# A change to a kernel

A Trainium2 kernel in raw Bass. Each change is traced through the code before it is run; then its result is given, and at the end why.

## The inputs

From the reference program:

~~~python
kernel_name = 'mk_seq_preln_d2_jaxref_r4_d866c9'
~~~

The reference program's inputs, by name, type and shape:

~~~text
L0_attn_x: float32 [16, 512, 256]
L0_attn_w_qkv: float32 [256, 768]
L0_attn_b_qkv: float32 [768]
L0_attn_w_out: float32 [256, 256]
L0_attn_b_out: float32 [256]
L0_ffn_U1: float32 [256, 64]
L0_ffn_V1: float32 [64, 1024]
L0_ffn_b1: float32 [1024]
L0_ffn_U2: float32 [1024, 64]
L0_ffn_V2: float32 [64, 256]
L0_ffn_b2: float32 [256]
L1_attn_Wqkv: float32 [16, 48]
L1_attn_bqkv: float32 [48]
L1_attn_Wr: float32 [256, 256]
L1_attn_br: float32 [256]
L1_ffn_w_up: float32 [1024, 256]
L1_ffn_w_down: float32 [256, 1024]
~~~

## The kernel

This version passes the check below. Parts that the changes do not touch are left out, as marked.

~~~python
from contextlib import ExitStack
import numpy as np
import concourse.bass as bass
from concourse import mybir
F32 = mybir.dt.float32
BF16 = mybir.dt.bfloat16
ALU = mybir.AluOpType
ACT = mybir.ActivationFunctionType
AX_X = mybir.AxisListType.X
P = 128
Q_PARTS = (0, 0, 1, 0, 2, 1)
K_PARTS = (0, 1, 0, 2, 0, 1)
# ... lines 13 to 18 left out
B_COLS = 640 + 8 * 128
# ... lines 20 to 36 left out
        for part in range(3):
# ... lines 38 to 42 left out
    def wait_ge(self, sem, value):
        name = sem.name
        if value > self.passed.get(name, 0):
            self.e.wait_ge(sem, value)
            self.passed[name] = value
def semaphores(nc, ctx, stage, names):
    return {n: ctx.enter_context(nc.semaphore(f"{stage}_{n}")) for n in names.split()}
class Net:
    def __init__(self, nc, ctx, B, L, D):
        self.nc, self.B, self.L, self.D = nc, B, L, D
        self.T = L // P
        sb = lambda n, s, d=F32: ctx.enter_context(nc.sbuf_tensor(n, s, d))
# ... lines 55 to 63 left out
        self.banks = [ctx.enter_context(nc.psum_tensor(f"bank{i}", [P, 512], F32)) for i in range(8)]
# ... lines 65 to 94 left out
    for pair in range(2):
# ... lines 96 to 101 left out
UNITS = units_of_group()
N_UNITS = len(UNITS)
# ... lines 104 to 106 left out
ATTEND = ((3,), (2,), (1, 0))
BACK_LAG = 10
TURN_SLOT = 3
S_BUFS, INV_BUFS, PROB_BUFS = 11, 3, 13
# ... lines 111 to 117 left out
def attended_by(n):
    g, u = divmod(n, N_UNITS)
    part = max(k for k, blocks in enumerate(ATTEND) for _, ib, _ in UNITS[u] if ib in blocks)
# ... lines 121 to 146 left out
        half, at = divmod(n, HALF_UNITS)
# ... lines 148 to 155 left out
class AttentionWeights:
    def __init__(self, net, ctx, kind, args):
        self.net, self.kind, self.args = net, kind, args
        sb = lambda n, s: ctx.enter_context(net.nc.sbuf_tensor(f"{kind}_{n}", s, F32))
        D = net.D
# ... lines 161 to 171 left out
    def load(self, q):
        a, D = self.args, self.net.D
# ... lines 174 to 190 left out
def load_start(net, ctx, x_dram, cf_dram, cb_dram, weights):
    nc = net.nc
    net.x_loaded = [ctx.enter_context(nc.semaphore(f"x{b}_loaded")) for b in range(net.B)]
    s = semaphores(nc, ctx, "start", "const_b const_f")
    with nc.sbuf_tensor("stage_b", [P, B_COLS], F32) as stage, nc.Block() as block:
# ... lines 196 to 223 left out
    g, at = divmod(n - RATIO_GROUP, N_UNITS)
    return g if at == 0 and 0 <= g < groups else None
def ratio_row_at(n, rows):
    for step, at in enumerate(RATIO_ROW):
# ... lines 228 to 243 left out
def ratio_attention(net, w):
    nc, B, L, D, T = net.nc, net.B, net.L, net.D, net.T
    halves, total = 2 * B, 2 * B * HALF_UNITS
    post = ratio_post_uses(total)
    with ExitStack() as ctx:
        s = semaphores(nc, ctx, "ratio", RATIO_SEMS)
        sb = lambda n, sh, d=F32: ctx.enter_context(nc.sbuf_tensor(f"ratio_{n}", sh, d))
        qs = sb("q_stack", [P, 2, HALF, L], BF16)
        ks = sb("k_stack", [P, 2, HALF, L], BF16)
        xnT = sb("xn_T", [P, 2, L])
        xn = sb("xn", [P, 2, D])
# ... lines 255 to 268 left out
        sq = sb("squares", [P, 2, L])
# ... lines 270 to 276 left out
        den_bank, dot_banks, exp_banks, o_bank, prep_bank, post_bank = bk[0], bk[1:3], bk[3:5], bk[5], bk[6], bk[7]
        sides = "qk"
        gathered = lambda half: (s[f"gathered{half % 2}"], 16 * 14 * (half // 2 + 1))
        def pe(q):
            e = q.e
            def turn_x(b, pair):
                use = ratio_prep(b, f"x{pair}")
                q.wait_ge(s["xn"], 2 * b + pair + 1)
                q.wait_ge(s["prep_read"], use - 1)
                turn_blocks(e, prep_bank, lambda t: xn[:, t % 2, :], pair, net.ident).then_inc(s["prep_filled"])
# ... lines 287 to 349 left out
            def turn_row(b, pair):
                q.wait_ge(s["post_read"], post["turned", b, pair] - 1)
# ... lines 352 to 372 left out
            for n in range(total + 2 * HALF_UNITS):
# ... lines 374 to 390 left out
                g, part = divmod(n - BACK_LAG - N_UNITS, N_UNITS)
                if 0 <= g < total // N_UNITS and part < len(ATTEND):
# ... lines 393 to 395 left out
                    attend(e, g, part, o_bank, values_ones, prob).then_inc(s["attended"])
        def act(q):
            e = q.e
            def inverse_root(n):
                wd = width(UNITS[n % N_UNITS])
                to = inv[:, n % INV_BUFS, 0:wd]
                q.wait_ge(s["denoms"], n + 1)
                q.wait_ge(s["ratio"], n - INV_BUFS + 1)
                e.activation(to, den_bank[:, 0:wd], ACT.Ln, scale=-2.0, bias=net.eps_ratio[:, :]).then_inc(s["log_den"])
                q.wait_ge(s["log_den"], n + 1)
                e.activation(to, to, ACT.Exp, scale=-0.5).then_inc(s["inv_root"])
# ... lines 407 to 412 left out
            def root(b):
# ... lines 414 to 417 left out
                e.activation(net.rstd[:, cols], net.rstd[:, cols], ACT.Exp, scale=-0.5).then_inc(s["rstd"])
            def keep_x(b, pair):
                q.wait_ge(s["prep_filled"], ratio_prep(b, f"x{pair}"))
                e.activation(xnT[:, :, pair * 256:(pair + 1) * 256],
                             prep_bank[:, :].rearrange("p (c t) -> p c t", c=2), ACT.Copy).then_inc(s["prep_read"])
            def split(half, side):
# ... lines 424 to 428 left out
                e.activation(parts[:, side, 0, :], prep_bank[:, :], ACT.Identity, bias=bias).then_inc(s["hi"])
                q.wait_ge(s["prep_filled"], ratio_prep(b - 1, f"n{m}") if b else 0)
                e.activation(sq[:, side, :], prep_bank[:, :], ACT.Square, bias=bias).then_inc(s["squares"])
            def norm(half):
# ... lines 433 to 436 left out
                e.activation(n_parts[:, 0, :], prep_bank[0:64, :], ACT.Copy).then_inc(s["norm_hi"])
            def keep_row(b, pair):
                q.wait_ge(s["post_filled"], post["turned", b, pair])
                e.activation(oT[:, :, :], post_bank[:, :].rearrange("p (c t) -> p c t", c=2), ACT.Copy).then_inc(s["post_read"])
# ... lines 441 to 465 left out
        def dve(q):
            e = q.e
            def normal(b, pair):
                q.wait_ge(net.x_loaded[b], 16)
                q.wait_ge(s["rstd"], b + 1)
                q.wait_ge(s["bn_aggr"], b + 1)
                q.wait_ge(s["prep_filled"], ratio_prep(b, "x0") if pair else ratio_prep(b - 1, "x1") if b else 0)
                for tt in range(2):
                    t = b * T + 2 * pair + tt
                    i = e.tensor_scalar(xn[:, tt, :], net.x[:, t, :], net.mean_var[:, t, 0:1],
                                        net.rstd[:, t:t + 1], ALU.subtract, ALU.mult)
                i.then_inc(s["xn"])
            def split(half, side):
# ... lines 479 to 481 left out
                e.scalar_tensor_tensor(out=rest[:, :], in0=prep_bank[:, :], scalar=w.bias_qk[:, 2 * side + m:2 * side + m + 1],
                                       in1=parts[:, side, 0, :], op0=ALU.add, op1=ALU.subtract).then_inc(s["prep_read"])
# ... lines 484 to 486 left out
            def norm(half):
                q.wait_ge(s["norm_hi"], half + 1)
                q.wait_ge(s["norm_lo"], half)
                e.tensor_tensor(n_rest[:, :], prep_bank[0:64, :], n_parts[:, 0, :], ALU.subtract).then_inc(s["prep_read"])
# ... lines 491 to 505 left out
            def ratio(n):
# ... lines 507 to 510 left out
                e.tensor_tensor(scores[:, n % S_BUFS, 0:wd], dot_banks[n % 2][:, 0:wd], inv[:, n % INV_BUFS, 0:wd],
                                ALU.mult).then_inc(s["ratio"])
# ... lines 513 to 529 left out
            def finish_group(g):
# ... lines 531 to 538 left out
                if b:
                    q.wait_ge(s["post_filled"], post["turned", b - 1, 1])
                e.tensor_tensor(out, view[:, :, :, 0:HD], rec[:, :, :].unsqueeze(3).to_broadcast([P, T, GROUP, HD]),
                                ALU.mult).then_inc(s["post_read"])
            def add_row(b, pair):
# ... lines 544 to 546 left out
                e.tensor_tensor(xs, post_bank[:, :].rearrange("p (t d) -> p t d", t=2), xs, ALU.add).then_inc(s["post_read"])
# ... lines 548 to 565 left out
            for n in range(total + 2 * HALF_UNITS):
# ... lines 567 to 584 left out
                g, part = divmod(n - BACK_LAG - N_UNITS, N_UNITS)
                if 0 <= g < total // N_UNITS and part == len(ATTEND) - 1:
                    keep_group(g)
        def pool(q):
            e = q.e
            def split(half, side):
                q.wait_ge(s["mid"], 2 * half + side + 1)
                e.tensor_tensor(parts[:, side, 2, :], rest[:, :], parts[:, side, 1, :], ALU.subtract).then_inc(s["lo"])
            def norm(half):
                q.wait_ge(s["norm_mid"], half + 1)
                e.tensor_tensor(n_parts[:, 2, :], n_rest[:, :], n_parts[:, 1, :], ALU.subtract).then_inc(s["norm_lo"])
            def split_maxima(pair):
                ms = pair % M_BUFS
                part = lambda k: m_parts[:, ms, 8 * k:8 * k + 8]
                q.wait_ge(s["maxima"], (pair + 1) * PAIR_UNITS)
                e.tensor_scalar(neg[:, ms, :], mx[:, ms, :], -1.0, None, ALU.mult).then_inc(s["m_neg"])
# ... lines 601 to 605 left out
                e.tensor_copy(part(0), neg[:, ms, :]).then_inc(s["m_hi"])
                q.wait_ge(s["m_hi"], pair + 1)
                e.tensor_tensor(m_rest[:, :], neg[:, ms, :], part(0), ALU.subtract).then_inc(s["m_rest"])
                q.wait_ge(s["m_rest"], pair + 1)
                e.tensor_copy(part(1), m_rest[:, :]).then_inc(s["m_mid"])
                q.wait_ge(s["m_mid"], pair + 1)
                e.tensor_tensor(part(2), m_rest[:, :], part(1), ALU.subtract).then_inc(s["m_lo"])
# ... lines 613 to 623 left out
            for n in range(total + 2 * HALF_UNITS):
# ... lines 625 to 631 left out
                if step == 0:
                    q.wait_ge(w.sem, w.loaded)
                    q.wait_ge(s["xn"], 2 * b + 2)
                    e.tensor_tensor(net.xb(b), net.xb(b), w.bias_o[:, :].unsqueeze(1).to_broadcast([P, T, D]),
                                    ALU.add).then_inc(s["x_bias"])
        def sp(q):
            e = q.e
            def send_parts(half, side):
# ... lines 640 to 643 left out
                for part in range(3):
                    e.dma_start(part_dram[side][half % 2][part].rearrange("d h t -> h d t"),
                                parts[:, side, part, :]).then_inc(s[f"parts_{sides[side]}"], 16)
# ... lines 647 to 653 left out
            def gather_parts(half):
# ... lines 655 to 659 left out
                for stack, side, order in ((qs, 0, Q_PARTS), (ks, 1, K_PARTS)):
                    for strip, part in enumerate(order):
                        e.dma_start(stack[strip * HD:(strip + 1) * HD, st, :, :],
                                    part_dram[side][st][part]).then_inc(sem, 16)
# ... lines 664 to 710 left out
def zeroed_attention(net, w):
    nc, B, L, D, T = net.nc, net.B, net.L, net.D, net.T
    halves, total = 2 * B, 2 * B * HALF_UNITS
    post = post_uses(total)
    with ExitStack() as ctx:
        s = semaphores(nc, ctx, "zeroed", ZEROED_SEMS)
        sb = lambda n, sh, d=F32: ctx.enter_context(nc.sbuf_tensor(f"zeroed_{n}", sh, d))
        qs = sb("q_stack", [P, 2, HALF, L], BF16)
        ks = sb("k_stack", [P, 2, HALF, L], BF16)
        xnT = sb("xn_T", [P, 2, L])
        xn = sb("xn", [P, 2, D])
# ... lines 722 to 742 left out
        dot_banks, exp_banks, o_bank, prep_bank, post_bank = bk[0:3], bk[3:5], bk[5], bk[6], bk[7]
# ... lines 744 to 746 left out
        def pe(q):
            e = q.e
            def turn_x(b, pair):
                q.wait_ge(s["xn"], 2 * b + pair + 1)
                q.wait_ge(s["prep_read"], zeroed_prep(b, f"x{pair}") - 1)
                turn_blocks(e, prep_bank, lambda t: xn[:, t % 2, :], pair, net.ident).then_inc(s["prep_filled"])
            def project(half, side):
# ... lines 754 to 756 left out
                e.matmul(prep_bank[:, :], w.w_in[:, side, :], xnT[:, m, :], start=True, stop=True).then_inc(s["prep_filled"])
# ... lines 758 to 807 left out
            def turn_row(b, pair):
                q.wait_ge(s["o_tok"], 4 * b + 4)
                q.wait_ge(s["post_read"], post["turned", b, pair] - 1)
# ... lines 811 to 818 left out
            def prepare(half, at):
                b, m = divmod(half, 2)
                if m == 0 and at in TURN_AT:
                    turn_x(b, TURN_AT.index(at))
# ... lines 823 to 830 left out
            for n in range(total + HALF_UNITS):
# ... lines 832 to 845 left out
                g, part = divmod(n - BACK_LAG - N_UNITS, N_UNITS)
                if 0 <= g < total // N_UNITS and part < len(ATTEND):
# ... lines 848 to 850 left out
                    attend(e, g, part, o_bank, values_ones, prob).then_inc(s["attended"])
        def act(q):
            e = q.e
            def root(b):
# ... lines 855 to 858 left out
                e.activation(net.rstd[:, cols], net.rstd[:, cols], ACT.Exp, scale=-0.5).then_inc(s["rstd"])
            def keep_x(b, pair):
                q.wait_ge(s["prep_filled"], zeroed_prep(b, f"x{pair}"))
                e.activation(xnT[:, :, pair * 256:(pair + 1) * 256],
                             prep_bank[:, :].rearrange("p (c t) -> p c t", c=2), ACT.Copy).then_inc(s["prep_read"])
            def split(half, side):
# ... lines 865 to 868 left out
                e.activation(parts[:, side, 0, :], prep_bank[:, :], ACT.Identity, bias=w.bias_qk[:, side:side + 1]).then_inc(s["hi"])
            def keep_suffix(b, pair):
                q.wait_ge(s["prep_filled"], zeroed_prep(b, f"s{pair}"))
                q.wait_ge(s["masked_part"], 4 * (b - 1))
                e.activation(suffix[:, b % 2, 2 * pair:2 * pair + 2, :], prep_bank[:, :].rearrange("p (t d) -> p t d", t=2),
                             ACT.Copy).then_inc(s["prep_read"])
            def masked_weight(pair):
# ... lines 876 to 878 left out
                e.activation(c_masked[:, ms, :], neg[:, ms, :], ACT.Exp, scale=0.25).then_inc(s["c_masked"])
            def exponential(n):
# ... lines 881 to 884 left out
                e.activation(prob[:, n % PROB_BUFS, 0:wd], exp_banks[n % 2][:, 0:wd], ACT.Exp, scale=0.25).then_inc(s["prob"])
            def keep_group(g):
# ... lines 887 to 889 left out
                e.activation(o_group[:, g % 2, :], o_bank[:, :], ACT.Copy).then_inc(s["o_group"])
            def keep_row(b, pair):
                q.wait_ge(s["post_filled"], post["turned", b, pair])
                e.activation(oT[:, :, :], post_bank[:, :].rearrange("p (c t) -> p c t", c=2), ACT.Copy).then_inc(s["post_read"])
            def prepare(half, at):
# ... lines 895 to 897 left out
                if m == 0 and at in TURN_AT:
                    keep_x(b, TURN_AT.index(at))
# ... lines 900 to 906 left out
            for n in range(total + HALF_UNITS):
# ... lines 908 to 916 left out
                g, part = divmod(n - BACK_LAG - N_UNITS, N_UNITS)
                if 0 <= g < total // N_UNITS and part == len(ATTEND) - 1:
                    keep_group(g)
        def dve(q):
            e = q.e
            def normal(b, pair):
                q.wait_ge(s["rstd"], b + 1)
                q.wait_ge(s["bn_aggr"], b + 1)
                q.wait_ge(s["prep_filled"], zeroed_prep(b, "x0") if pair else zeroed_prep(b - 1, "x1") if b else 0)
                for tt in range(2):
                    t = b * T + 2 * pair + tt
                    i = e.tensor_scalar(xn[:, tt, :], net.x[:, t, :], net.mean_var[:, t, 0:1],
                                        net.rstd[:, t:t + 1], ALU.subtract, ALU.mult)
                i.then_inc(s["xn"])
            def split(half, side):
# ... lines 932 to 934 left out
                e.scalar_tensor_tensor(out=rest[:, :], in0=prep_bank[:, :], scalar=w.bias_qk[:, side:side + 1],
                                       in1=parts[:, side, 0, :], op0=ALU.add, op1=ALU.subtract).then_inc(s["prep_read"])
# ... lines 937 to 939 left out
            def values(half, pair):
# ... lines 941 to 946 left out
                for tt in range(2):
                    i = e.tensor_tensor(values_ones[:, half % 2, 2 * pair + tt, :, 0:HD], by_head(prep_bank[:, tt * P:(tt + 1) * P]),
                                        by_head(w.bias_v[:, m * P:(m + 1) * P]), ALU.add)
# ... lines 950 to 958 left out
            def split_maxima(pair, step):
                ms = pair % M_BUFS
                part = lambda k: m_parts[:, ms, 8 * k:8 * k + 8]
                if step == 0:
                    q.wait_ge(s["maxima"], (pair + 1) * PAIR_UNITS)
                    q.wait_ge(s["c_masked"], pair - M_BUFS + 1)
                    e.tensor_scalar(neg[:, ms, :], mx[:, ms, :], 0.0, -1.0, ALU.max, ALU.mult).then_inc(s["m_neg"])
                if step == 1:
# ... lines 967 to 969 left out
                    e.tensor_copy(part(0), neg[:, ms, :]).then_inc(s["m_hi"])
                if step == 2:
                    q.wait_ge(s["m_hi"], pair + 1)
                    e.tensor_tensor(m_rest[:, 0, :], neg[:, ms, :], part(0), ALU.subtract).then_inc(s["m_rest0"])
                if step == 3:
                    q.wait_ge(s["m_rest0"], pair + 1)
                    e.tensor_copy(part(1), m_rest[:, 0, :]).then_inc(s["m_mid"])
                if step == 4:
                    q.wait_ge(s["m_mid"], pair + 1)
                    e.tensor_tensor(m_rest[:, 1, :], m_rest[:, 0, :], part(1), ALU.subtract).then_inc(s["m_rest1"])
                if step == 5:
                    q.wait_ge(s["m_rest1"], pair + 1)
                    e.tensor_copy(part(2), m_rest[:, 1, :]).then_inc(s["m_lo"])
# ... lines 983 to 986 left out
            def finish_group(g):
# ... lines 988 to 994 left out
                e.tensor_tensor(rec[:, :, :], view[:, :, :, HD], cnt, ALU.add).then_inc(s["den_sum"])
                e.tensor_tensor(sums, view[:, :, :, 0:HD], sums, ALU.add).then_inc(s["post_read"])
# ... lines 997 to 1000 left out
                if b:
                    q.wait_ge(s["post_filled"], post["turned", b - 1, 1])
                e.tensor_tensor(out, sums, rec[:, :, :].unsqueeze(3).to_broadcast([P, T, GROUP, HD]), ALU.mult).then_inc(s["o_tok"])
            def add_row(b, pair):
# ... lines 1005 to 1007 left out
                e.tensor_tensor(xs, post_bank[:, :].rearrange("p (t d) -> p t d", t=2), xs, ALU.add).then_inc(s["post_read"])
            def prepare(half, at):
# ... lines 1010 to 1012 left out
                if m == 0 and at in XN_AT:
                    normal(b, XN_AT.index(at))
# ... lines 1015 to 1044 left out
        def pool(q):
            e = q.e
            def split(half, side):
                q.wait_ge(s["mid"], 2 * half + side + 1)
                e.tensor_tensor(parts[:, side, 2, :], rest[:, :], parts[:, side, 1, :], ALU.subtract).then_inc(s["lo"])
# ... lines 1050 to 1057 left out
            def masked_part(g):
# ... lines 1059 to 1062 left out
                for k in range(2):
                    c = c_masked[:, (2 * g + k) % M_BUFS, :].rearrange("p (h t) -> p t h", h=2)
                    sums = suffix[:, b % 2, :, gb * 64 + k * 32:gb * 64 + (k + 1) * 32]
                    e.tensor_tensor(num[:, g % 2, :, 2 * k:2 * k + 2, :], sums.rearrange("p t (h d) -> p t h d", h=2),
                                    c.unsqueeze(3).to_broadcast([P, T, 2, HD]), ALU.mult)
                    i = e.tensor_tensor(c_cnt[:, g % 2, :, 2 * k:2 * k + 2], c,
                                        net.cf[:, F_COUNT:F_COUNT + T].unsqueeze(2).to_broadcast([P, T, 2]), ALU.mult)
# ... lines 1070 to 1078 left out
            for n in range(total + HALF_UNITS):
# ... lines 1080 to 1082 left out
                if half and half % 2 == 0 and at == ROW_AT:
                    b = half // 2 - 1
                    q.wait_ge(w.sem, w.loaded)
                    q.wait_ge(s["xn"], 2 * b + 2)
                    e.tensor_tensor(net.xb(b), net.xb(b), w.bias_o[:, :].unsqueeze(1).to_broadcast([P, T, D]),
                                    ALU.add).then_inc(s["x_bias"])
                g, part = divmod(n - BACK_LAG - N_UNITS, N_UNITS)
                if 0 <= g < total // N_UNITS and part == len(ATTEND) - 1:
                    masked_part(g)
        def sp(q):
# ... lines 1093 to 1100 left out
            def gather(half):
# ... lines 1102 to 1106 left out
                for stack, side, order in ((qs, 0, Q_PARTS), (ks, 1, K_PARTS)):
                    for strip, part in enumerate(order):
                        e.dma_start(stack[strip * HD:(strip + 1) * HD, st, :, :],
                                    part_dram[side][st][part].rearrange("(h d) t -> d h t", d=HD)).then_inc(sem, 16)
# ... lines 1111 to 1122 left out
        with nc.Block() as block:
            @block.sync
            def _(e):
                sp(Seq(e))
            @block.scalar
            def _(e):
                act(Seq(e))
            @block.vector
            def _(e):
                dve(Seq(e))
            @block.gpsimd
            def _(e):
                pool(Seq(e))
            @block.tensor
            def _(e):
                pe(Seq(e))
F = 1024
FC = F // P
# ... lines 1141 to 1152 stand in the diff
    nc, B, L, D, T = net.nc, net.B, net.L, net.D, net.T
    n_slots = B * FC
    PREP_AT = {"xa": 1, "xb": 2, "rank": 3}
    W_FIRST, TURNS = 17, 16
    def weight_step(n):
        b, f = divmod(n, FC)
        if b < B - 1:
            return 4 * b + f - 4 if f >= 4 else -1
        return 4 * (B - 1) + f if f < FC else -1
    order = [(0, "xa"), (0, "xb"), (0, "rank")]
    for n in range(n_slots):
        b, f = divmod(n, FC)
        for what, at in PREP_AT.items():
            if b + 1 < B and f == at:
                order.append((b + 1, what))
        k = weight_step(n)
        if k in (5, 10):
            order.append(("sum", k // 10))
# ... lines 1171 to 1174 left out
    with ExitStack() as ctx:
        sb = lambda n, s, d=F32: ctx.enter_context(nc.sbuf_tensor(n, s, d))
        sems = semaphores(nc, ctx, "lowrank", """std scale xn prep_filled prep_read weights x_bias up gelu down
            rank_out post_filled post_read """ + TERNARY_SEMS)
        s = sems
        scale = sb("lowrank_x_scale", [P, B * T])
        xn = sb("lowrank_xn", [P, 2, D])
        xnT = sb("lowrank_xn_T", [P, 2, 2, L])
        hidden = sb("lowrank_hidden", [P, H_BUFS, L])
        u1 = sb("lowrank_u1", [P, 2, RANK])
        v1 = sb("lowrank_v1", [RANK, F])
        u2 = sb("lowrank_u2", [P, FC, RANK])
        v2 = sb("lowrank_v2_twice", [P, D])
        b1 = sb("lowrank_b1", [P, FC])
        b2 = sb("lowrank_b2", [P, D])
        rank_in = sb("lowrank_rank_in", [RANK, 2, L])
        rank_sums = sb("lowrank_rank_out", [P, 2, L])
        n_w = F * D // P
# ... lines 1193 to 1196 left out
        bk = net.banks
        h_banks, prep_bank, post_bank, down_banks = bk[0:2], bk[2], bk[3], bk[4:8]
        loaded = 16 * 7
        turns = [(0, row, col) for col in range(2) for row in range(0, 8, 2)] + [(1, 0, col) for col in range(8)]
        def pe(q):
            e = q.e
            def turn_x(b, pair):
                q.wait_ge(s["xn"], 2 * b + pair + 1)
                q.wait_ge(s["prep_read"], prep[b, ("xa", "xb")[pair]] - 1)
                turn_blocks(e, prep_bank, lambda t: xn[:, t % 2, :], pair, net.ident).then_inc(s["prep_filled"])
            def rank(b):
                q.wait_ge(s["weights"], loaded)
                q.wait_ge(s["prep_read"], prep[b, "rank"] - 1)
                for c in range(2):
                    i = e.matmul(prep_bank[0:RANK, :], u1[:, c, :], xnT[:, b % 2, c, :], start=(c == 0), stop=(c == 1))
                i.then_inc(s["prep_filled"])
            def prepare(b, f):
                if f in (1, 2):
                    turn_x(b, f - 1)
                if f == 3:
                    rank(b)
            def quantise(step):
                if step in (5, 10):
                    k = step // 10
                    q.wait_ge(s["w_abs_row"], k + 1)
                    q.wait_ge(s["prep_read"], prep["sum", k] - 1)
# ... lines 1223 to 1229 stand in the diff
                        i = e.transpose(prep_bank[:, j * P:(j + 1) * P],
                                        w_pos[:, k, (row + j) * cols + col * P:(row + j) * cols + (col + 1) * P], net.ident)
                    i.then_inc(s["prep_filled"])
            def up(n):
                b, f = divmod(n, FC)
                q.wait_ge(s["prep_read"], prep[b, "rank"])
                q.wait_ge(s["gelu"], n - 1)
                e.matmul(h_banks[n % 2][:, :], v1[:, f * P:(f + 1) * P], rank_in[:, b % 2, :],
                         start=True, stop=True).then_inc(s["up"])
            def down(n):
                b, f = divmod(n, FC)
                q.wait_ge(s["gelu"], n + 1)
                q.wait_ge(s["rank_out"], b - 3)
                for k in range(2):
                    i = e.matmul(down_banks[b % 4][k * RANK:(k + 1) * RANK, :], u2[:, f - 1 + k, :],
                                 hidden[:, (n - 1 + k) % H_BUFS, :], start=(f == 1), stop=(f == FC - 1), skip_group_check=True)
                i.then_inc(s["down"])
            def out(b, pair):
                q.wait_ge(s["rank_out"], b + 1)
                q.wait_ge(s["post_read"], post(b, pair) - 1)
                for tt in range(2):
                    t = 2 * pair + tt
                    i = e.matmul(post_bank[:, tt * D:(tt + 1) * D], rank_sums[:, b % 2, t * P:(t + 1) * P], v2[:, :],
# ... lines 1253 to 1256 left out
            for n in range(n_slots + FC):
                b, f = divmod(n, FC)
                if n < n_slots:
                    up(n)
                m = n - DOWN_LAG
                if 0 <= m < n_slots and m % 2:
                    down(m)
                if b + 1 < B:
                    prepare(b + 1, f)
                if n < n_slots:
# ... lines 1267 to 1269 left out
        def act(q):
            e = q.e
            e.activation(scale[:, :], net.mean_var[:, :, 1], ACT.Sqrt, bias=net.eps_ln[:, :]).then_inc(s["std"])
            for n in range(n_slots):
                b, f = divmod(n, FC)
                q.wait_ge(s["weights"], loaded)
                q.wait_ge(s["up"], n + 1)
                q.wait_ge(s["down"], (n - H_BUFS) // 2 + 1)
                e.activation(hidden[:, n % H_BUFS, :], h_banks[n % 2][:, :], ACT.Gelu_apprx_tanh,
                             bias=b1[:, f:f + 1]).then_inc(s["gelu"])
                step = weight_step(n) - W_FIRST
                if 0 <= step < TURNS:
                    k, row, col = turns[step]
                    q.wait_ge(s["prep_filled"], prep["turn", step])
                    dst = (ternary.up, ternary.down)[k]
                    e.activation(dst[:, col, row * P:(row + 2) * P], prep_bank[:, 0:2 * P], ACT.Copy).then_inc(s["prep_read"])
        def dve(q):
            e = q.e
            def normal(b, pair):
                q.wait_ge(s["scale"], 1)
                q.wait_ge(s["prep_filled"], prep[b, "xa"] if pair else prep[b - 1, "xb"] if b else 0)
                for tt in range(2):
                    t = b * T + 2 * pair + tt
                    i = e.tensor_scalar(xn[:, tt, :], net.x[:, t, :], net.mean_var[:, t, 0:1], scale[:, t:t + 1],
                                        ALU.subtract, ALU.mult)
                i.then_inc(s["xn"])
            def keep_x(b, pair):
                q.wait_ge(s["prep_filled"], prep[b, ("xa", "xb")[pair]])
                if b >= 2:
                    q.wait_ge(s["prep_read"], prep[b - 2, "rank"])
                e.tensor_copy(xnT[:, b % 2, :, pair * 256:(pair + 1) * 256],
                              prep_bank[:, :].rearrange("p (c t) -> p c t", c=2)).then_inc(s["prep_read"])
            def keep_rank(b):
                q.wait_ge(s["prep_filled"], prep[b, "rank"])
                q.wait_ge(s["up"], (b - 1) * FC)
                e.tensor_copy(rank_in[:, b % 2, :], prep_bank[0:RANK, :]).then_inc(s["prep_read"])
            def prepare(b, f):
                if f in (1, 2):
                    keep_x(b, f - 1)
                if f < 2:
                    normal(b, f)
                if f == 3:
                    keep_rank(b)
            def quantise(step):
                if step in (1, 3):
                    k = step // 2
                    q.wait_ge(s[("up_loaded", "down_loaded")[k]], 16)
                    e.scalar_tensor_tensor(out=w_pos[:, k, :], in0=w_loaded[:, k, :], scalar=-1.0, in1=w_loaded[:, k, :],
                                           op0=ALU.mult, op1=ALU.max).then_inc(s["w_abs"])
                if step in (2, 4):
                    k = step // 2 - 1
                    q.wait_ge(s["w_abs"], k + 1)
                    e.tensor_reduce(w_th[:, k, 0:1], w_pos[:, k, :], AX_X, ALU.add).then_inc(s["w_abs_row"])
                if step in (5, 10):
                    k = step // 10
                    q.wait_ge(s["prep_filled"], prep["sum", k])
                    e.tensor_scalar(w_th[:, k, 1:2], prep_bank[:, 0:1], 1.0 / (F * D), 0.5, ALU.mult, ALU.mult).then_inc(s["prep_read"])
                    q.wait_ge(s["prep_read"], prep["sum", k])
                    e.tensor_scalar(w_th[:, k, 2:3], w_th[:, k, 1:2], -1.0, None, ALU.mult).then_inc(s["neg_threshold"])
            def keep_sums(b):
                q.wait_ge(s["down"], 4 * b + 4)
                q.wait_ge(s["post_filled"], 2 * (b - 1))
                e.tensor_copy(rank_sums[:, b % 2, :], down_banks[b % 4][:, :]).then_inc(s["rank_out"])
            def add(b, pair):
# ... lines 1334 to 1336 left out
                e.tensor_tensor(xs, post_bank[:, :].rearrange("p (t d) -> p t d", t=2), xs, ALU.add).then_inc(s["post_read"])
            zeroed.zero(q)
            q.wait_ge(s["std"], 1)
            e.reciprocal(scale[:, :], scale[:, :]).then_inc(s["scale"])
            for f in range(4):
                prepare(0, f)
            for n in range(n_slots + FC):
                b, f = divmod(n, FC)
                if b + 1 < B:
                    prepare(b + 1, f)
                if n < n_slots:
# ... lines 1348 to 1350 left out
                if b and f in (4, 5):
                    add(b - 1, f - 4)
        def pool(q):
            e = q.e
            def bias(b):
                q.wait_ge(s["weights"], loaded)
                q.wait_ge(s["xn"], 2 * b + 2)
                e.tensor_tensor(net.xb(b), net.xb(b), b2[:, :].unsqueeze(1).to_broadcast([P, T, D]), ALU.add).then_inc(s["x_bias"])
            def quantise(step):
                k, i = divmod(step - 5, 5)
                if k not in (0, 1):
                    return
                w, pos, neg = w_loaded[:, k, :], w_pos[:, k, :], w_neg[:, k, :]
                if i == 0:
                    q.wait_ge(s["prep_read"], prep["sum", k])
                    e.tensor_scalar(pos, w, w_th[:, k, 1:2], None, ALU.is_gt).then_inc(s["w_above"])
                    q.wait_ge(s["neg_threshold"], k + 1)
                    e.tensor_scalar(neg, w, w_th[:, k, 2:3], None, ALU.is_lt).then_inc(s["w_below"])
                if i == 2:
# ... lines 1370 to 1381 stand in the diff
                if b + 1 < B and f == 3:
                    bias(b + 1)
                quantise(weight_step(n))
        def sp(q):
            e = q.e
            e.dma_start(u1[:, :, :], args["U1"].rearrange("(c p) r -> p c r", p=P)).then_inc(s["weights"], 16)
            e.dma_start(v1[:, :], args["V1"]).then_inc(s["weights"], 16)
            e.dma_start(u2[:, :, :], args["U2"].rearrange("(f p) r -> p f r", p=P)).then_inc(s["weights"], 16)
            for k in range(2):
                e.dma_start(v2[k * RANK:(k + 1) * RANK, :], args["V2"]).then_inc(s["weights"], 16)
            e.dma_start(b1[:, :], args["b1"].rearrange("(f p) -> p f", p=P), allow_slow_non_contiguous=True).then_inc(s["weights"], 16)
            e.dma_start(b2[:, :], args["b2"].partition_broadcast(P)).then_inc(s["weights"], 16)
            for k, (name, rows) in enumerate((("w_up", 8), ("w_down", 2))):
                e.dma_start(w_loaded[:, k, :].rearrange("p (g n) -> p g n", g=rows),
                            ternary.args[name].rearrange("(g p) n -> p g n", p=P)).then_inc(s[("up_loaded", "down_loaded")[k]], 16)
            zeroed.load(q)
        with nc.Block() as block:
            @block.sync
            def _(e):
                sp(Seq(e))
            @block.scalar
            def _(e):
                act(Seq(e))
            @block.vector
            def _(e):
                dve(Seq(e))
            @block.gpsimd
            def _(e):
                pool(Seq(e))
# ... lines 1411 to 1428 stand in the diff
        bk = net.banks
        h_banks, prep_bank, post_bank, down_banks = bk[0:2], bk[2], bk[3], bk[4:8]
        summed = lambda n: (n // FC) * (FC - 1) + n % FC
        def pe(q):
# ... lines 1433 to 1456 stand in the diff
                q.wait_ge(s["h_rms"], b)
                for t in range(T):
                    i = e.matmul(post_bank[:, t:t + 1], total[:, b % 2, t * P:(t + 1) * P], net.ones[:, 0:1],
                                 start=True, stop=True)
                i.then_inc(s["h_rows"])
            turn_x(0, 0)
            turn_x(0, 1)
            for n in range(n_slots + FC):
# ... lines 1465 to 1488 stand in the diff
        def dve(q):
            e = q.e
            def normal(b, pair):
                q.wait_ge(s["scale"], 2)
                q.wait_ge(s["turned"], 2 * b + pair)
                for tt in range(2):
                    t = b * T + 2 * pair + tt
# ... lines 1496 to 1518 stand in the diff
                e.tensor_scalar(out, out, 1e-8, None, ALU.add).then_inc(s["h_rms_eps"])
                q.wait_ge(s["h_rms_eps"], b + 1)
                e.reciprocal(out, out).then_inc(s["h_scale"])
                q.wait_ge(s["h_scale"], b + 1)
                q.wait_ge(s["down"], (b + 1) * FC)
                for t in range(T):
                    xs = net.x[:, b * T + t, :]
                    i = e.scalar_tensor_tensor(out=xs, in0=down_banks[2 * (b % 2) + t // 2][:, (t % 2) * D:(t % 2 + 1) * D],
                                               scalar=hs[:, b % 2, t:t + 1], in1=xs, op0=ALU.mult, op1=ALU.add)
                i.then_inc(s["x_added"])
            q.wait_ge(s["std"], 1)
            e.reciprocal(scale[:, :], scale[:, :]).then_inc(s["scale"])
            q.wait_ge(s["std"], 2)
            q.wait_ge(s["scale"], 1)
            e.tensor_tensor(rms[:, :], rms[:, :], scale[:, :], ALU.mult).then_inc(s["rms"])
            q.wait_ge(s["rms"], 1)
            e.tensor_scalar(rms[:, :], rms[:, :], 1e-8, None, ALU.add).then_inc(s["rms"])
            q.wait_ge(s["rms"], 2)
# ... lines 1537 to 1556 stand in the diff
            for n in range(n_slots):
                b, f = divmod(n, FC)
                if f:
                    q.wait_ge(s["h_squared"], n + 1)
                    if f > 1:
                        q.wait_ge(s["h_summed"], summed(n) - 1)
                    e.tensor_tensor(total[:, b % 2, :], total[:, b % 2, :], sq[:, n % 2, :], ALU.add).then_inc(s["h_summed"])
        def sp(q):
            e = q.e
            for b in range(B):
                q.wait_ge(s["x_added"], b + 1)
                e.dma_start(result[b].rearrange("(t p) d -> p t d", p=P), net.xb(b)).then_inc(s["stored"], 16)
            q.wait_ge(s["stored"], 16 * B)
            e.nop()
        with nc.Block() as block:
            @block.sync
            def _(e):
                sp(Seq(e))
# ... lines 1575 to 1586 left out
def two_layer_kernel(nc, a, out):
    B, L, D = a["L0_attn_x"].shape
    with ExitStack() as ctx:
        net = Net(nc, ctx, B, L, D)
# ... lines 1591 to 1596 left out
        ternary = TernaryWeights(net, ctx, {k: a[f"L1_ffn_{k}"] for k in ("w_up", "w_down")})
        zeroed = AttentionWeights(net, ctx, "zeroed", {
            "w_in": a["L1_attn_Wqkv"], "b_in": a["L1_attn_bqkv"],
            "w_o": a["L1_attn_Wr"], "b_o": a["L1_attn_br"]})
        lowrank_feed_forward(net, {k: a[f"L0_ffn_{k}"] for k in ("U1", "V1", "b1", "U2", "V2", "b2")}, ternary, zeroed)
        zeroed_attention(net, zeroed)
        ternary_feed_forward(net, ternary, out)
# ... lines 1604 to 1620 left out
~~~

## The check

Each version is built for the chip and then run in the instruction-level simulator with its race detector on. The run must end, and the outputs must be finite and agree with the reference within bounds. A version can fail by a data race, a semaphore race, a deadlock, NaN or inf, wrong values, a read of memory that it has not written, or a refusal by the build. The simulator fills memory that was never written with NaN and refuses most reads of bytes that still belong to an earlier tile. The race detector takes semaphore waits and drains, with what follows from them, as order. Queue order serves between TensorE's matmuls and transposes, except in the row-tile case below; on another engine it does not order a compute instruction's write after an earlier compute instruction's read, whatever the distance. It also counts as data races, when nothing orders them, two engines on one PSUM bank and 32-partition quadrant, reads included; two matmuls from different row tiles of one tiling mode into one bank and quadrant; and two Pool instructions in which different Q7 cores both read or both write the same 16 partitions, the cores being counted from each operand's start partition. A wait on an engine's compute instruction covers its earlier compute instructions. Most reads of SBUF or PSUM bytes last written under another tensor's name are refused, padding included.

## Change 1, to the kernel above

~~~diff
--- before.py
+++ after.py
@@ -1141,12 +1141,11 @@
 RANK = 64
 DOWN_LAG = 2
 H_BUFS = 4
-TERNARY_SEMS = """up_loaded down_loaded w_abs w_abs_row w_abs_sum threshold neg_threshold w_above w_below w_t
-    w_t_less w_q"""
+TERNARY_SEMS = "up_loaded down_loaded w_abs w_abs_row neg_threshold w_above w_below w_t"
 class TernaryWeights:
     def __init__(self, net, ctx, args):
         self.net, self.args = net, args
-        sb = lambda n, s: ctx.enter_context(net.nc.sbuf_tensor(f"ternary_{n}", s, F32))
+        sb = lambda n, s: ctx.enter_context(net.nc.sbuf_tensor(f"ternary_{n}", s, BF16))
         self.up = sb("w_up_T", [P, 2, F])
         self.down = sb("w_down_T", [P, FC, net.D])
 def lowrank_feed_forward(net, args, ternary, zeroed):
@@ -1223,7 +1222,7 @@
                     e.matmul(prep_bank[:, 0:1], net.ones, w_th[:, k, 0:1], start=True, stop=True).then_inc(s["prep_filled"])
                 if W_FIRST <= step < W_FIRST + TURNS:
                     k, row, col = turns[step - W_FIRST]
-                    q.wait_ge(s["w_q"], k + 1)
+                    q.wait_ge(s["w_t"], k + 1)
                     q.wait_ge(s["prep_read"], prep["turn", step - W_FIRST] - 1)
                     cols = (2, 8)[k] * P
                     for j in range(2):
@@ -1370,12 +1369,6 @@
                     q.wait_ge(s["w_above"], k + 1)
                     q.wait_ge(s["w_below"], k + 1)
                     e.tensor_tensor(pos, pos, neg, ALU.subtract).then_inc(s["w_t"])
-                if i == 3:
-                    q.wait_ge(s["w_t"], k + 1)
-                    e.tensor_tensor(pos, pos, w, ALU.subtract).then_inc(s["w_t_less"])
-                if i == 4:
-                    q.wait_ge(s["w_t_less"], k + 1)
-                    e.tensor_tensor(pos, pos, w, ALU.add).then_inc(s["w_q"])
             bias(0)
             for n in range(n_slots):
                 b, f = divmod(n, FC)
@@ -1411,18 +1404,21 @@
             @block.tensor
             def _(e):
                 pe(Seq(e))
+T_LAG = 3
 def ternary_feed_forward(net, ternary, result):
     nc, B, L, D, T = net.nc, net.B, net.L, net.D, net.T
     n_slots = B * FC
     with ExitStack() as ctx:
         sb = lambda n, s, d=F32: ctx.enter_context(nc.sbuf_tensor(f"ternary_{n}", s, d))
-        s = semaphores(nc, ctx, "ternary", """std scale rms xn turned xnT up gelu h_squared h_summed down h_rows h_rms
-            h_rms_eps h_scale x_added stored""")
+        s = semaphores(nc, ctx, "ternary", """std scale rms xn turned x_hi x_rest x_mid x_lo up gelu h_hi h_squared h_rest h_mid h_lo
+            h_summed down h_rows h_rms h_rms_eps h_scale x_added stored""")
         scale = sb("x_scale", [P, B * T])
         rms = sb("x_rms", [P, B * T])
         xn = sb("xn", [P, 2, D])
-        xnT = sb("xn_T", [P, 2, 2, L])
-        hidden = sb("hidden", [P, H_BUFS, L])
+        x_parts = sb("x_parts", [P, 2, 3, 2, L], BF16)
+        x_rest = sb("x_rest", [P, 2, L // 2])
+        h_parts = sb("h_parts", [P, H_BUFS, 3, L], BF16)
+        h_rest = sb("h_rest", [P, 2, L])
         sq = sb("squares", [P, 2, L])
         total = sb("square_sum", [P, 2, L])
         hs = sb("h_scale", [P, 2, T])
@@ -1433,24 +1429,28 @@
             e = q.e
             def turn_x(b, pair):
                 q.wait_ge(s["xn"], 2 * b + pair + 1)
-                q.wait_ge(s["xnT"], 2 * b + pair)
+                q.wait_ge(s["x_rest"], 2 * b + pair)
                 turn_blocks(e, prep_bank, lambda t: xn[:, t % 2, :], pair, net.ident).then_inc(s["turned"])
             def up(n):
                 b, f = divmod(n, FC)
-                q.wait_ge(s["xnT"], 2 * b + 2)
-                q.wait_ge(s["gelu"], n - 1)
+                q.wait_ge(s["x_lo"], 2 * b + 2)
+                q.wait_ge(s["h_rest"], n - 1)
                 for c in range(2):
-                    i = e.matmul(h_banks[n % 2][:, :], ternary.up[:, c, f * P:(f + 1) * P], xnT[:, b % 2, c, :],
-                                 start=(c == 0), stop=(c == 1))
+                    for part in range(3):
+                        i = e.matmul(h_banks[n % 2][:, :], ternary.up[:, c, f * P:(f + 1) * P], x_parts[:, b % 2, part, c, :],
+                                     start=(c == 0 and part == 0), stop=(c == 1 and part == 2))
                 i.then_inc(s["up"])
             def down(n):
                 b, f = divmod(n, FC)
                 banks = down_banks[2 * (b % 2):2 * (b % 2) + 2]
-                q.wait_ge(s["gelu"], n + 1)
+                q.wait_ge(s["h_lo"], n + 1)
                 q.wait_ge(s["x_added"], b - 1)
                 for t in range(T):
-                    i = e.matmul(banks[t // 2][:, (t % 2) * D:(t % 2 + 1) * D], hidden[:, n % H_BUFS, t * P:(t + 1) * P],
-                                 ternary.down[:, f, :], start=(f == 0 and t % 2 == 0), stop=(f == FC - 1), skip_group_check=True)
+                    for part in range(3):
+                        i = e.matmul(banks[t // 2][:, (t % 2) * D:(t % 2 + 1) * D],
+                                     h_parts[:, n % H_BUFS, part, t * P:(t + 1) * P], ternary.down[:, f, :],
+                                     start=(f == 0 and t % 2 == 0 and part == 0), stop=(f == FC - 1 and part == 2),
+                                     skip_group_check=True)
                 i.then_inc(s["down"])
             def row_sums(b):
                 q.wait_ge(s["h_summed"], (b + 1) * (FC - 1))
@@ -1465,24 +1465,50 @@
                 b, f = divmod(n, FC)
                 if n < n_slots:
                     up(n)
-                if 0 <= n - DOWN_LAG < n_slots:
-                    down(n - DOWN_LAG)
-                if b + 1 < B and f in (1, 2):
-                    turn_x(b + 1, f - 1)
-                if b and f == 2:
+                if 0 <= n - T_LAG < n_slots:
+                    down(n - T_LAG)
+                if b + 1 < B and f in (1, 3):
+                    turn_x(b + 1, f // 2)
+                if b and f == 3:
                     row_sums(b - 1)
         def act(q):
             e = q.e
+            def keep_x(b, pair):
+                q.wait_ge(s["turned"], 2 * b + pair + 1)
+                q.wait_ge(s["up"], (b - 1) * FC)
+                e.activation(x_parts[:, b % 2, 0, :, pair * 256:(pair + 1) * 256],
+                             prep_bank[:, :].rearrange("p (c t) -> p c t", c=2), ACT.Copy).then_inc(s["x_hi"])
+            def gelu(n):
+                q.wait_ge(s["up"], n + 1)
+                e.activation(h_banks[n % 2][:, :], h_banks[n % 2][:, :], ACT.Gelu).then_inc(s["gelu"])
+            def high_part(n):
+                q.wait_ge(s["gelu"], n + 1)
+                q.wait_ge(s["down"], n - H_BUFS + 1)
+                e.activation(h_parts[:, n % H_BUFS, 0, :], h_banks[n % 2][:, :], ACT.Copy).then_inc(s["h_hi"])
+            def square(n):
+                b, f = divmod(n, FC)
+                to = sq[:, n % 2, :]
+                if f == 0:
+                    q.wait_ge(s["h_rows"], b - 1)
+                    to = total[:, b % 2, :]
+                else:
+                    used = n - 4 if f == 2 else n - 2
+                    if used > 0:
+                        q.wait_ge(s["h_summed"], summed(used))
+                e.activation(to, h_banks[n % 2][:, :], ACT.Square).then_inc(s["h_squared"])
             e.activation(scale[:, :], net.mean_var[:, :, 1], ACT.Sqrt, bias=net.eps_ln[:, :]).then_inc(s["std"])
             e.activation(rms[:, :], net.mean_var[:, :, 1], ACT.Sqrt).then_inc(s["std"])
+            keep_x(0, 0)
+            keep_x(0, 1)
             for n in range(n_slots + FC):
                 b, f = divmod(n, FC)
                 if n < n_slots:
-                    q.wait_ge(s["up"], n + 1)
-                    q.wait_ge(s["down"], n - H_BUFS + 1)
-                    q.wait_ge(s["h_squared"], n - H_BUFS + 1)
-                    e.activation(hidden[:, n % H_BUFS, :], h_banks[n % 2][:, :], ACT.Gelu).then_inc(s["gelu"])
-                if b and f == 3:
+                    gelu(n)
+                    high_part(n)
+                    square(n)
+                if b + 1 < B and f in (1, 3):
+                    keep_x(b + 1, f // 2)
+                if b and f == 4:
                     q.wait_ge(s["h_rows"], b)
                     q.wait_ge(s["x_added"], b - 2)
                     e.activation(hs[:, (b - 1) % 2, :], post_bank[:, 0:T], ACT.Sqrt, scale=1.0 / F).then_inc(s["h_rms"])
@@ -1496,23 +1522,32 @@
                     i = e.tensor_scalar(xn[:, tt, :], net.x[:, t, :], net.mean_var[:, t, 0:1], scale[:, t:t + 1],
                                         ALU.subtract, ALU.mult)
                 i.then_inc(s["xn"])
-            def keep_x(b, pair):
-                q.wait_ge(s["turned"], 2 * b + pair + 1)
+            def split_x(b, pair):
+                at = 2 * b + pair
+                part = lambda k: x_parts[:, b % 2, k, :, pair * 256:(pair + 1) * 256]
+                q.wait_ge(s["x_hi"], at + 1)
                 q.wait_ge(s["up"], (b - 1) * FC)
-                e.tensor_copy(xnT[:, b % 2, :, pair * 256:(pair + 1) * 256],
-                              prep_bank[:, :].rearrange("p (c t) -> p c t", c=2)).then_inc(s["xnT"])
-            def square(n):
-                b, f = divmod(n, FC)
-                h = hidden[:, n % H_BUFS, :]
-                q.wait_ge(s["gelu"], n + 1)
-                if f == 0:
-                    q.wait_ge(s["h_rows"], b - 1)
-                    e.tensor_tensor(total[:, b % 2, :], h, h, ALU.mult).then_inc(s["h_squared"])
-                    return
-                used = n - 4 if f == 2 else n - 2
-                if used > 0:
-                    q.wait_ge(s["h_summed"], summed(used))
-                e.tensor_tensor(sq[:, n % 2, :], h, h, ALU.mult).then_inc(s["h_squared"])
+                q.wait_ge(s["x_lo"], at)
+                e.tensor_tensor(x_rest[:, :, :], prep_bank[:, :].rearrange("p (c t) -> p c t", c=2), part(0),
+                                ALU.subtract).then_inc(s["x_rest"])
+                q.wait_ge(s["x_rest"], at + 1)
+                e.tensor_copy(part(1), x_rest[:, :, :]).then_inc(s["x_mid"])
+                q.wait_ge(s["x_mid"], at + 1)
+                e.tensor_tensor(part(2), x_rest[:, :, :], part(1), ALU.subtract).then_inc(s["x_lo"])
+            def split_rest(n):
+                q.wait_ge(s["h_hi"], n + 1)
+                q.wait_ge(s["h_squared"], n + 1)
+                q.wait_ge(s["h_lo"], n - 1)
+                e.tensor_tensor(h_rest[:, n % 2, :], h_banks[n % 2][:, :], h_parts[:, n % H_BUFS, 0, :],
+                                ALU.subtract).then_inc(s["h_rest"])
+            def split_mid(n):
+                q.wait_ge(s["h_rest"], n + 1)
+                q.wait_ge(s["down"], n - H_BUFS + 1)
+                e.tensor_copy(h_parts[:, n % H_BUFS, 1, :], h_rest[:, n % 2, :]).then_inc(s["h_mid"])
+            def split_low(n):
+                q.wait_ge(s["h_mid"], n + 1)
+                e.tensor_tensor(h_parts[:, n % H_BUFS, 2, :], h_rest[:, n % 2, :], h_parts[:, n % H_BUFS, 1, :],
+                                ALU.subtract).then_inc(s["h_lo"])
             def finish(b):
                 out = hs[:, b % 2, :]
                 q.wait_ge(s["h_rms"], b + 1)
@@ -1537,20 +1572,23 @@
             e.reciprocal(rms[:, :], rms[:, :]).then_inc(s["rms"])
             q.wait_ge(s["rms"], 3)
             e.tensor_tensor(scale[:, :], scale[:, :], rms[:, :], ALU.mult).then_inc(s["scale"])
-            normal(0, 0)
-            keep_x(0, 0)
-            normal(0, 1)
-            keep_x(0, 1)
+            for pair in range(2):
+                normal(0, pair)
+                split_x(0, pair)
             for n in range(n_slots + FC):
                 b, f = divmod(n, FC)
                 if n < n_slots:
-                    square(n)
+                    split_rest(n)
+                if 0 <= n - 1 < n_slots:
+                    split_low(n - 1)
+                if n < n_slots:
+                    split_mid(n)
                 if b + 1 < B:
-                    if f in (1, 2):
-                        keep_x(b + 1, f - 1)
-                    if f < 2:
-                        normal(b + 1, f)
-                if b and f == 3:
+                    if f in (0, 2):
+                        normal(b + 1, f // 2)
+                    if f in (1, 3):
+                        split_x(b + 1, f // 2)
+                if b and f == 4:
                     finish(b - 1)
         def pool(q):
             e = q.e
~~~

### Trace

1. The hunks in order.
 - `TERNARY_SEMS` loses four names, and `ternary.up` and `ternary.down` become BF16.
 - The PE weight turn waits on `w_t` instead of `w_q`.
 - Pool steps `i == 3` and `i == 4` are removed.
 - `T_LAG = 3` is added. `xnT` and `hidden` give way to `x_parts`, `x_rest`, `h_parts` and `h_rest`, with new semaphores.
 - PE `turn_x`, `up` and `down` get new waits and three parts. Turns move to f 1 and 3, row sums to f 3.
 - ACT takes `keep_x`, in-place GELU in `h_banks`, `high_part` and `square`.
 - DVE gets `split_x`, `split_rest`, `split_mid` and `split_low`. `finish` moves to f 4.

2. Weights. `e.tensor_tensor(pos, pos, neg, ALU.subtract).then_inc(s["w_t"])` fires once per k, at weight steps 7 and 12. The turns begin at step 17 and wait `w_t` ≥ k+1, so `pos` is complete. The removed steps computed (t−w)+w, which is t up to rounding, so the values 0 and ±1 remain and BF16 holds them exactly. ACT writes them from `prep_bank` (fp32 PSUM) into SBUF, which is legal for a narrow dtype. The printed lines use none of the dropped names; lines 1171–1174 and 1193–1196 are left out.

3. Space. Per partition, 16 KiB goes (`hidden` 8, `xnT` 8). Added are `x_parts` 12, `x_rest` 2, `h_parts` 12 and `h_rest` 4, so 30 KiB. The weights shrink from 16 KiB to 8. The last stage grows by 6 KiB, and `lowrank_feed_forward` and `zeroed_attention` shrink by 8. The total cannot be formed from the printed lines.

4. x path, start. PE `turn_x(0,0)` waits `xn` ≥ 1, and `x_rest` ≥ 0 is skipped. ACT `keep_x(0,0)` waits `turned` ≥ 1 and writes part 0. DVE `split_x(0,0)` waits `x_hi` ≥ 1, so ACT and DVE never read `prep_bank` together. `turn_x(0,1)` waits `x_rest` ≥ 1, after both readers. DVE `normal(0,1)` follows `split_x(0,0)` and waits `turned` ≥ 1. No cycle forms: PE needs `x_rest` 1 and `xn` 2, and both come from DVE work that depends only on the first turn.

5. x path, a middle trip, b+1 = 2. Could the writes strike parts that PE still reads? Slot 0 was last read by ups 0–7. `keep_x(2,0)` and `split_x(2,0)` both wait `up` ≥ 8, which closes that. The single `x_rest` buffer is rewritten after `x_lo` ≥ 4, and that increment covers the earlier copy and subtract. Mid and low each wait on their input's semaphore. `up(16)` waits `x_lo` ≥ 6, which carries `x_hi` with it because DVE waited on it. `normal(2,1)` at f 2 waits `turned` ≥ 5, and that turn sits at PE f 1.

6. h banks. `up(n)` writes `h_banks[n % 2]` after `h_rest` ≥ n−1, so `split_rest(n-2)` has read the bank. That split waited `h_hi` and `h_squared`, so all three ACT accesses are finished too. GELU in place reads and writes fp32 PSUM, legal for ScalarE. `high_part` waits `gelu` ≥ n+1 and `square` follows it on the same engine with that wait already passed. The two are reads of the bank, so they need no order between them. DVE reads after `h_squared` ≥ n+1. ACT meanwhile works on the other bank. No two engines meet in one bank and quadrant.

7. h parts. `high_part(4)` waits `down` ≥ 1. `down(0)` waited `h_lo` ≥ 1, which follows DVE's reads of slot 0, so both PE and DVE readers are done. `split_mid(4)` waits `down` ≥ 1, and `split_low(4)`, later on DVE, inherits it. `h_rest[:, n % 2]`: `split_rest(2)` waits `h_lo` ≥ 1, so mid 0 and low 0 have read slot 0. DVE order in trip n is rest(n), low(n−1), mid(n); low(n−1) needs `h_mid` ≥ n, from trip n−1. The last low, n_slots−1, runs at n = n_slots through `0 <= n - 1 < n_slots`.

8. Could the lag deadlock? At PE trip n, `up(n)` needs rest(n−2), and `down(n-3)` needs low(n−3), in DVE trip n−2. DVE trip n−2 needs up(n−2), already issued, and `down` ≥ n−5, reached by PE trip n−3. ACT `high_part(n)` needs `down` ≥ n−3, which is down(n−4) at PE trip n−1. Every dependence points to an earlier trip or to an earlier part of the same one. H_BUFS = 4 just suffices for T_LAG = 3.

9. Squares. Now ACT writes `sq` and `total`. At n = 3, `used` = 1 and the wait is `h_summed` ≥ 1. At n = 10 (f 2), slot 0 was last used at n = 6, and `summed(6)` = 6. At n = 9, `used` = 7 gives 7. `total[b % 2]` at f 0 waits `h_rows` ≥ b−1, so the row sums of b−2 are done and with them Pool's adds. Pool waits `h_squared` ≥ n+1, and from f 2 also on its own previous add.

10. Tail order. `row_sums(b-1)` at PE f 3 needs `h_summed` ≥ 7b, all from squares up to 8b−1. ACT at f 4 waits `h_rows` ≥ b and DVE `finish` at f 4 waits `h_rms` ≥ b. It also needs `down` ≥ 8b: down(8b−1) is PE trip 8b+2. `down(8b)` waits `x_added` ≥ b−1, from DVE trip 8(b−1)+4. The last batch: n = n_slots+2 runs the final down, +3 the row sums, +4 the finish, within the n_slots+FC trips.

11. PSUM accumulation. The Trainium skill's PSUM page states that `first_mm` clears the bits of the whole bank in the written quadrants, and that a later matmul without it overwrites where the bit is clear. In `down`, start is set only for f 0, t even, part 0. The odd t then finds clear bits on its own columns: part 0 overwrites, parts 1 and 2 add. In `up`, start at (c 0, part 0) and stop at (1, 2) frame six matmuls. Both operands are BF16 in all nine forms.

12. Precision. Three BF16 parts hold about 24 bits of an fp32 value, and the ternary factor is exact. Products accumulate in fp32, so results stay close to the former fp32 path. Each DVE subtract has at most one PSUM input; the DVE's narrow outputs go to SBUF.

13. Weighing. No wait is left unmatched, each new semaphore is incremented on one engine, and every new buffer is written before its first read. The riskiest access is `up(n)` overwriting an `h_banks` slot that ACT and DVE both read; `q.wait_ge(s["h_rest"], n - 1)` closes it, because rest itself waited on `h_squared`. The forecast is a pass, with residual doubt over space and unprinted lines.

Verdict before the run: it passes the check (chance of passing: 89 in 100).

### Result

The version passed the check. It also gave the right result on a Trainium2 chip.

## Why change 1 passed

A near version failed with a data race:

~~~text
PsumBankConflict: PSUM bank conflict (core 0): DVE READ(bank0) and the earlier Activation READ(bank0) both use PSUM bank 0, partitions 0-31, and nothing orders them: the earlier instruction is Activation instruction #3352 and engine DVE is only synchronized with Activation instructions through #3351.
Prior Instruction I-52366 : ACT Activation out=[dt.float32@ternary_square_sum_set:[[1024, 128], [1, 512]]] in=[dt.float32@bank0_set:[[512, 128], [1, 512]], 0, 1, 0] func=ActivationFunctionType.Square  update:S[ternary_h_squared]++1
[cut]
~~~

From that version to this one:

~~~diff
--- before.py
+++ after.py
@@ -1436,5 +1436,4 @@
                 q.wait_ge(s["x_lo"], 2 * b + 2)
                 q.wait_ge(s["h_rest"], n - 1)
-                q.wait_ge(s["h_squared"], n - 1)
                 for c in range(2):
                     for part in range(3):
@@ -1538,4 +1537,5 @@
             def split_rest(n):
                 q.wait_ge(s["h_hi"], n + 1)
+                q.wait_ge(s["h_squared"], n + 1)
                 q.wait_ge(s["h_lo"], n - 1)
                 e.tensor_tensor(h_rest[:, n % 2, :], h_banks[n % 2][:, :], h_parts[:, n % H_BUFS, 0, :],
~~~

The change makes three users share each `h_banks` bank. PE `up(n)` writes it. ACT then rewrites it with GELU and reads it in `high_part` and `square`, and DVE `split_rest` reads it. The weakest spot is the DVE read beside the last ACT read, the Square. `q.wait_ge(s["h_squared"], n + 1)` in `split_rest` keeps them apart.

The near version lacked that line. Of ACT's semaphores it waited only `h_hi` ≥ n+1, which covers GELU and the Copy but not the Square issued after them. Its message names exactly that: an ACT Square reading bank0, instruction #3352, with DVE synchronized only through #3351 (likely the `high_part` Copy). The DVE instruction is not printed; the `split_rest` subtract is the likely one.

The near version's `h_squared` wait in `up` guarded only PE's overwrite two units later, not the DVE read. Once `split_rest` waits on the Square, `q.wait_ge(s["h_rest"], n - 1)` covers both readers, so dropping the PE wait is sound.

The deciding rule, that reads by two engines on one bank and quadrant conflict, is in the check and the message. The Trainium skill's PSUM page agrees, reporting ScalarE-read against VectorE-read collisions on silicon. The near version on a chip: not run.

The trace in hindsight. Step 6 decided it: "DVE reads after `h_squared` ≥ n+1". That is the wait the near version lacked, and it keeps the ACT Square and the DVE subtract out of one bank. Step 13 named PE's overwrite as the riskiest access, and its closing argument rests on the same wait.

One remark is false: step 8's "H_BUFS = 4 just suffices for T_LAG = 3". With three buffers `high_part(n)` would wait on down(n−3), which PE issues right after `up(n)` and which needs only DVE trip n−2, so no cycle would form. The other steps hold, and the counts in steps 3 and 7 to 10 agree with the code on recount.

Step 3 could not form a space total, and step 2 could not see every use of the dropped semaphore names; the build and the pass settle both. Step 12's precision estimate is consistent with the simulator check and, separately, with the right result on the chip.

To carry over. When an engine gains a second read of a PSUM bank after the one whose semaphore another engine waits on, check that this last access and the other engine's read of that bank are ordered, whichever comes first, since reads by two engines on one bank and quadrant conflict too when nothing orders them.
